# A change to a kernel

A Trainium2 kernel in raw Bass. Each change is traced through the code before it is run; then its result is given, and at the end why.

## The inputs

From the reference program:

~~~python
kernel_name = 'mk_flamingo_gated_d1_seqx_r4_ab3ac4'
~~~

The reference program's inputs, by name, type and shape:

~~~text
x: float32 [4, 512, 512]
ctx_2048: float32 [4, 512, 512]
g_xattn: float32 [1]
g_ffn: float32 [1]
L0_ffn_Wg: float32 [512, 8]
L0_ffn_w1: float32 [8, 512, 2048]
L0_ffn_w2: float32 [8, 2048, 512]
~~~

## The kernel

This version passes the check below. Parts that the changes do not touch are left out, as marked.

~~~python
from contextlib import ExitStack
import concourse.bass as bass
from concourse import mybir
F32 = mybir.dt.float32
F16 = mybir.dt.float16
I32 = mybir.dt.int32
ALU = mybir.AluOpType
ACT = mybir.ActivationFunctionType
X = mybir.AxisListType.X
P = 128
B, T, D = 4, 512, 512
E, F = 8, 2048
S = B * T
C = 640
MT = T // P
NT = S // P
KD = D // P
NF = F // P
NS = C // P
WIDE = 512
FULL = WIDE // P
REST = C - WIDE
PART = 32
PARTS = REST // PART
ORDER = [0, 1, FULL, 2, 3]
EPS = 1e-5
FP8_MAX = 448.0
ACT_EPS, W_EPS = 1e-4, 1e-6
EXPONENT = 0x7F800000
TOP_MANTISSA = 0x00400000
SNAP = 2.0 ** 20
SNAP_MIN = 1.5 * 2.0 ** 14
W_TOP = 32.0
W_LEAST = 2.0 ** -100
GATE_SCALE = 2.0 ** 14
SKIP = 4096.0
def need(eng, sem, value):
    if not isinstance(value, int) or value > 0:
        eng.wait_ge(sem, value)
def alone(eng, sem):
    eng.sem_inc(sem, 1)
class Chain:
    def __init__(self, eng, sem, base, steps):
        self.eng, self.sem, self.base, self.steps, self.n = eng, sem, base, steps, 0
    def step(self, ins):
        ins.then_inc(self.sem, 1)
        self.n += 1
        self.eng.wait_ge(self.sem, self.base + self.n)
    def end(self):
        assert self.n == self.steps, (self.n, self.steps)
def build(nc, x, ctx_in, g_xattn, g_ffn, wg, w1, w2, out, xsplit):
    with ExitStack() as stack:
        def sb(name, shape, dt):
            return stack.enter_context(nc.sbuf_tensor(name, shape, dt))
        def ps(name, shape, dt):
            return stack.enter_context(nc.psum_tensor(name, shape, dt))
        def sem(name):
            return stack.enter_context(nc.semaphore(name))
# ... lines 59 to 69 left out
        KB = 256
        region = sb("region", [P, 102 * KB], F32)
        def cut(start_kib, kib, dt=F32):
            piece = region[:, start_kib * KB:(start_kib + kib) * KB]
            return piece if dt == F32 else piece.bitcast(dt)
        w2_split = cut(0, 32, F16).rearrange("p (h f d) -> p h f d", h=2, f=NF)
        hidden = cut(32, 40, F16).rearrange("p (h f c) -> p h f c", h=2, f=NF)
        xT = cut(72, 10, F16).rearrange("p (j c) -> p j c", j=2 * KD)
        x_slots = cut(82, 10, F16).rearrange("p (s c) -> p s c", s=NS)
        acc = cut(92, 10).rearrange("p (s d) -> p s d", s=NS)
        x_all = cut(0, 32).rearrange("p (i d) -> p i d", i=NT)
# ... lines 81 to 93 left out
        before = sb("before", [P, P], F16)
# ... lines 95 to 150 left out
        marks_ps = ps("marks_ps", [P, 512], F32)
        xT_ps = ps("xT_ps", [P, 2 * KD, P], F16)
        def products(f):
            return mm1[0][:, f % 2, :]
        rest1 = mm1[1][:, 0, :].rearrange("p (f c) -> p f c", f=NF)
        rest2 = mm1[1][:, 1, :]
        turn = [mm1[k // 2][:, k % 2, :] for k in range(KD)]
        prod = [mm2[0][:, :], mm2[1][:, :], xT_ps[:, :, :].rearrange("p j t -> p (j t)").bitcast(F32), marks_ps[:, :]]
        xT_banks = [xT_ps, mm2[0][:, :].bitcast(F16).rearrange("p (j t) -> p j t", j=2 * KD)]
        gates_ps = turn[0][0:E, :]
        logit_ps = turn[1][:, 0:MT * E].rearrange("p (m e) -> p m e", m=MT)
        within_ps = marks_ps[:, 0:NT * E].rearrange("p (i e) -> p i e", i=NT)
        total_ps = mm1[0][:, 0, 0:NT * E].rearrange("p (i e) -> p i e", i=NT)
        found_ps = marks_ps[:, 0:NS * 3].rearrange("p (s c) -> p s c", s=NS)
        names = """x_first x_rest ctx_landed consts_in w1_in0 w1_in1 w1_in2 w1_in3 w2_in0 w2_in1
        w2_in2 w2_in3 rows_out split_out split_free const_base consts tanh_ready
        x_up_ready x_upped c_up_ready c_upped x_rounded ln1 var1 std1_ready centred ctop ctop_all xq_ready cq_ready xT_turned cT_turned xqT_ready
        cqT_ready prod_done prod_read ln2 var2 std2_ready norm_scale xn_ready xn_hi split_ready
        xnT_turned xnT_ready gates_done gates_kept logits_done logits_read route exp_in exp_out chosen_ready counts_done loads_ready
        pool_passed dve_passed pe_passed picked onehot_ready found_done found_read idx_ready
        peak1_in peak1_out peak2_in peak2_out scale1_ready scale2_ready scaling
        peaked now_ready w1_hi w1_lo w2_hi w2_lo mm1_done hidden_hi hidden_done mm2_done combined
        turned_slots xT_ready rest_first rest_more rest_hi rest_lo rest2_done rest2_read rest_sum""".split()
        q = {n: sem(n) for n in names}
        w1_in = [q[f"w1_in{k}"] for k in range(KD)]
        w2_in = [q[f"w2_in{k}"] for k in range(KD)]
        x_got = [sem(f"x_got{s}") for s in range(NS)]
        acc_got = [sem(f"acc_got{s}") for s in range(NS)]
        rows_back = [sem(f"rows_back{s}") for s in range(NS)]
        LN1_STEPS, LN1_HEAD, LN2_STEPS = 19, 2, 7
        FIND_STEPS, SCALE_STEPS = 3, 3
        WF = NF // KD
        block = stack.enter_context(nc.Block())
        @block.sync
        def _(sp):
            sp.dma_start(x_all[:, 0:MT, :], x_t[:, 0:MT, :]).then_inc(q["x_first"], 16)
            sp.dma_start(cq.rearrange("p (m d) -> p m d", m=MT), ctx_t[0]).then_inc(q["ctx_landed"], 16)
            sp.dma_start(x_all[:, MT:NT, :], x_t[:, MT:NT, :]).then_inc(q["x_rest"], 16)
            def load_w1(e, after):
                for k in range(KD):
                    if after is not None:
                        sp.wait_ge(q["w1_lo"], after + k + 1)
                    sp.dma_start(w1_stage[:, k, :], w1_t[e, :, k, :]).then_inc(w1_in[k], 16)
            def load_w2(e, after):
                for k in range(KD):
                    if after is not None:
                        sp.wait_ge(q["w2_lo"], after + WF * (k + 1))
                    sp.dma_start(w2_stage[:, WF * k:WF * (k + 1), :],
                                 w2_t[e, :, WF * k:WF * (k + 1), :]).then_inc(w2_in[k], 16)
            def load_context(b):
                sp.wait_ge(q["cT_turned"], b * KD)
                sp.dma_start(cq.rearrange("p (m d) -> p m d", m=MT), ctx_t[b]).then_inc(q["ctx_landed"], 16)
            def store(b):
                sp.wait_ge(q["split_ready"], b + 1)
                sp.dma_start(out_t[b], x_all[:, bass.ds(b * MT, MT), :]).then_inc(q["rows_out"], 16)
                sp.dma_start(xsplit_t[b], xn_split.rearrange("p m h d -> p m (h d)")).then_inc(q["split_out"], 16)
                sp.wait_ge(q["split_out"], 16 * b + 16)
                sp.sem_inc(q["split_free"], 1)
            sp.sem_inc(q["split_free"], 1)
            load_context(1)
            load_w1(0, None)
            load_w2(0, None)
            with nc.sync.Fori(1, B - 1) as b:
                load_context(b + 1)
                store(b - 1)
            store(B - 2)
            store(B - 1)
            sp.wait_ge(x_got[NS - 1], 16)
            with nc.sync.Fori(0, E - 1) as e:
                load_w1(e + 1, e * KD)
                load_w2(e + 1, e * NF)
        @block.gpsimd
        def _(pool):
            pool.dma_start(wg_sb[:, :, :], wg_t).then_inc(q["consts_in"], 16)
            pool.dma_start(gains[:, 0:1], g_xattn.unsqueeze(0).broadcast_to([P, 1])).then_inc(q["consts_in"], 16)
            pool.dma_start(gains[:, 1:2], g_ffn.unsqueeze(0).broadcast_to([P, 1])).then_inc(q["consts_in"], 16)
            for t, v in ((ident32, 0.0), (ident16, 0.0), (before, 0.0), (ones16, 1.0), (lower_e, 0.0)):
                last = nc.gpsimd.memset(t[:], v)
            last.then_inc(q["const_base"], 1)
            pool.wait_ge(q["const_base"], 1)
            for t in (ident32, ident16):
                nc.gpsimd.affine_select(out=t[:, :], in_=t[:, :], compare_op=ALU.not_equal, fill=1.0, base=0,
                                        pattern=[[-1, P]], channel_multiplier=1)
            nc.gpsimd.affine_select(out=before[:, :], in_=before[:, :], compare_op=ALU.is_ge, fill=1.0, base=0,
                                    pattern=[[-1, P]], channel_multiplier=1)
            nc.gpsimd.affine_select(out=lower_e[:, :, :], in_=lower_e[:, :, :], compare_op=ALU.is_ge, fill=1.0,
                                    base=0, pattern=[[-1, E], [1, E]], channel_multiplier=0)
            nc.gpsimd.iota(slot_iota[:, :], [[1, C]], base=0, channel_multiplier=0,
                           allow_small_or_imprecise_dtypes=True)
            nc.gpsimd.iota(marks[:, :, :, 0], [[0, E], [P, NT]], base=1, channel_multiplier=1,
                           allow_small_or_imprecise_dtypes=True).then_inc(q["consts"], 1)
            def context_peaks(b):
                pool.wait_ge(q["ctop"], b + 1)
                alone(pool, q["pool_passed"])
                nc.gpsimd.partition_all_reduce(c_all[:, :], c_top[:, :], P,
                                               bass.bass_isa.ReduceOp.max).then_inc(q["ctop_all"], 1)
            def low_rows(b):
                pool.wait_ge(q["xn_hi"], b + 1)
                alone(pool, q["pool_passed"])
                nc.gpsimd.tensor_tensor(xn_split[:, :, 1, :], xn[:, :, :], xn_split[:, :, 0, :],
                                        ALU.subtract).then_inc(q["split_ready"], 1)
            def context_up(b):
                pool.wait_ge(q["c_up_ready"], b + 1)
                alone(pool, q["pool_passed"])
                parts = cq.rearrange("p (j d) -> p j d", d=P)
                nc.gpsimd.tensor_tensor(parts, parts, c_up[:, :].unsqueeze(2).broadcast_to([P, MT * KD, P]),
                                        ALU.mult).then_inc(q["c_upped"], 1)
            for b in range(2):
                context_peaks(b)
                context_up(b)
            with nc.gpsimd.Fori(1, B - 1) as b:
                context_peaks(b + 1)
                context_up(b + 1)
                low_rows(b - 1)
            def weight_peak(j, n):
                pool.wait_ge(q[f"peak{j + 1}_in"], n + 1)
                alone(pool, q["pool_passed"])
                nc.gpsimd.partition_all_reduce(peak_all[:, j:j + 1], peak[:, j:j + 1], P,
                                               bass.bass_isa.ReduceOp.max).then_inc(q[f"peak{j + 1}_out"], 1)
            def gather_x(n):
                pool.wait_ge(q["idx_ready"], n + 1)
                alone(pool, q["pool_passed"])
                for s in range(NS):
                    pool.indirect_dma_start(
                        x_slots[:, s, :], None, xsplit,
                        bass.IndirectOffsetOnAxis(ap=row_next[:, s:s + 1], axis=0)).then_inc(x_got[s], 16)
            def gather_acc():
                for s in range(NS):
                    pool.indirect_dma_start(
                        acc[:, s, :], None, out_rows,
                        bass.IndirectOffsetOnAxis(ap=row_next[:, s:s + 1], axis=0)).then_inc(acc_got[s], 16)
            def scatter(e, s):
                pool.wait_ge(q["combined"], e * NS + ORDER.index(s) + 2)
                alone(pool, q["pool_passed"])
                pool.indirect_dma_start(
                    out_rows, bass.IndirectOffsetOnAxis(ap=back_now[:, s:s + 1], axis=0), acc[:, s, :], None,
                    bounds_check=S - 1, oob_is_err=False).then_inc(rows_back[s], 16)
            low_rows(B - 2)
            weight_peak(0, 0)
            low_rows(B - 1)
            weight_peak(1, 0)
            pool.wait_ge(q["rows_out"], 16 * B)
            pool.wait_ge(q["split_out"], 16 * B)
            gather_x(0)
            gather_acc()
            with nc.gpsimd.Fori(0, E - 1) as e:
                weight_peak(0, e + 1)
                gather_x(e + 1)
                scatter(e, ORDER[0])
                weight_peak(1, e + 1)
                for s in ORDER[1:]:
                    scatter(e, s)
                for s in range(NS):
                    pool.wait_ge(rows_back[s], 16 * e + 16)
                    alone(pool, q["pool_passed"])
                gather_acc()
            for s in ORDER:
                scatter(E - 1, s)
            for s in range(NS):
                pool.wait_ge(rows_back[s], 16 * E)
        @block.tensor
        def _(pe):
            def turn_inputs(b):
                pe.wait_ge(q["cq_ready"], b + 1)
# ... lines 315 to 327 left out
            def attend(b):
                for m in range(MT):
                    need(pe, q["prod_read"], (b - 1) * MT + m + 1)
                    for k in range(KD):
                        mm = pe.matmul(prod[m], xqT[:, k, m * P:(m + 1) * P], cqT[:, k, :],
                                       start=(k == 0), stop=(k == KD - 1))
                    mm.then_inc(q["prod_done"], 1)
            def turn_logits(b):
                pe.wait_ge(q["gates_kept"], b + 1)
                alone(pe, q["pe_passed"])
                for m in range(MT):
                    mm = pe.transpose(logit_ps[:, m, :], gates[:, m * P:(m + 1) * P], ident32[0:E, 0:E])
                mm.then_inc(q["logits_done"], 1)
            def router(b, first=False):
                pe.wait_ge(q["xn_ready"], b + 1)
                for k in range(KD):
                    for m in range(MT):
                        mm = pe.transpose(turn[k][:, m * P:(m + 1) * P], xn[:, m, k * P:(k + 1) * P], ident32[:, :])
                    mm.then_inc(q["xnT_turned"], 1)
                pe.wait_ge(q["xnT_ready"], b * KD + KD)
                if not first:
                    turn_logits(b - 1)
                for k in range(KD):
                    mm = pe.matmul(gates_ps, wg_sb[:, k, :], xnT[:, k, :], start=(k == 0), stop=(k == KD - 1))
                mm.then_inc(q["gates_done"], 1)
            pe.wait_ge(q["consts"], 1)
            def logits_taken(b):
                pe.wait_ge(q["gates_kept"], b + 1)
                pe.wait_ge(q["logits_read"], b + 1)
# ... lines 357 to 360 left out
            pe.wait_ge(q["consts_in"], 48)
            router(0, first=True)
            with nc.tensor.Fori(2, B) as b:
                logits_taken(b - 2)
                turn_inputs(b)
                attend(b)
                router(b - 1)
            logits_taken(B - 2)
            router(B - 1)
            logits_taken(B - 1)
            turn_logits(B - 1)
            pe.wait_ge(q["chosen_ready"], 1)
            flat = chosen16[:, :, :].rearrange("p i e -> p (i e)")
            pe.matmul(marks_ps[:, 0:NT * E], before[:, :], flat, start=True, stop=True)
            pe.matmul(mm1[0][:, 0, 0:NT * E], ones16[:, :], flat, start=True, stop=True).then_inc(q["counts_done"], 1)
            def find(n, i):
                if i == 0:
                    pe.wait_ge(q["found_read"], n + 1)
                pe.wait_ge(q["onehot_ready"], n * NT + i + 1)
                for s in range(NS):
                    mm = pe.matmul(found_ps[:, s, :], onehot[:, i % 2, s * P:(s + 1) * P], marks_now[:, i, :],
                                   start=(i == 0 and s == 0), stop=(i == NT - 1), skip_group_check=True)
                mm.then_inc(q["found_done"], 1)
            def turn_slots(n, s, into=xT_ps, free=None):
                pe.wait_ge(x_got[s], 16 * n + 16)
                need(pe, q["xT_ready"], n * NS + s if free is None else free)
                for j in range(2 * KD):
                    mm = pe.transpose(into[:, j, :], x_slots[:, s, j * P:(j + 1) * P], ident16[:, :])
                mm.then_inc(q["turned_slots"], 1)
            for i in range(NT):
                find(0, i)
            for s in range(NS):
                turn_slots(0, s, xT_banks[s % 2], s - 1)
            PASSES = ((0, 0), (0, 1), (1, 0))
            def first_rest(c, step=None):
                start = WIDE + PART * c
                for f in range(NF):
                    for k in range(KD):
                        for wh, xh in PASSES:
                            mm = pe.matmul(rest1[:, f, :], w1_split[:, wh, k, f * P:(f + 1) * P],
                                           xT[:, xh * KD + k, bass.ds(start, PART)],
                                           start=(k == 0 and wh + xh == 0), stop=(k == KD - 1 and wh == 1))
                    if step is not None:
                        step(f)
                return mm
            def second(e, s, last, first=0, end=NF, extra=None):
                if first == 0:
                    pe.wait_ge(q["combined"], e * NS + (1 if s < 2 else ORDER.index(s - 2) + 2))
                for f in range(first, end):
                    if s == 0:
                        pe.wait_ge(q["w2_lo"], e * NF + f + 1)
                        pe.wait_ge(q["hidden_done"], e * NF + f + 3)
                    if not last and s >= 2 and f % 4 == 2:
                        n = (s - 2) * 4 + f // 4
                        if n < NS:
                            turn_slots(e + 1, n)
                    for hh, wh in PASSES:
                        mm = pe.matmul(mm2[s % 2][:, :], hidden[:, hh, f, s * P:(s + 1) * P], w2_split[:, wh, f, :],
                                       start=(f == 0 and hh + wh == 0), stop=(f == NF - 1 and hh == 1))
                if end == NF:
                    mm.then_inc(q["mm2_done"], 1)
            def bump(name):
                pe.matmul(rest2[:, 0:E], ident16[:, :], ones16[:, 0:E], start=True, stop=True).then_inc(q[name], 1)
            def no_rest(e, last):
                pe.wait_ge(q["rest2_read"], e + 1)
                bump("rest_first")
                for c in range(1, PARTS):
                    bump("rest_more")
                bump("rest2_done")
                second(e, 1, last)
            def some_rest(e, last):
                pe.wait_ge(q["rest_lo"], e * PARTS + 1)
                def with_second(f):
                    if f % 2 == 1:
                        second(e, 1, last, f // 2, f // 2 + 1)
                first_rest(0, with_second).then_inc(q["rest_first"], 1)
            def small_rest(e, last):
                pe.wait_ge(q["rest2_read"], e + 1)
                for c in range(1, PARTS):
                    bump("rest_more")
                second(e, 1, last, NF // 2, NF)
                pe.wait_ge(q["rest_lo"], e * PARTS + 2)
                for f in range(0, NF, PARTS):
                    for hh, wh in PASSES:
                        for g in range(PARTS):
                            mm = pe.matmul(rest2[PART * g:PART * (g + 1), :], hidden[:, hh, f + g, WIDE:WIDE + PART],
                                           w2_split[:, wh, f + g, :], start=(f == 0 and hh + wh == 0),
                                           stop=(f + PARTS >= NF and hh == 1))
                mm.then_inc(q["rest2_done"], 1)
            def large_rest(e, last):
                with nc.tensor.Fori(1, PARTS) as c:
                    pe.wait_ge(q["rest_lo"], e * PARTS + c + 1)
                    first_rest(c).then_inc(q["rest_more"], 1)
                second(e, 1, last, NF // 2, NF)
                pe.wait_ge(q["rest2_read"], e + 1)
                pe.wait_ge(q["rest_lo"], e * PARTS + PARTS + 1)
                for f in range(NF):
                    for hh, wh in PASSES:
                        mm = pe.matmul(rest2, hidden[:, hh, f, WIDE:C], w2_split[:, wh, f, :],
                                       start=(f == 0 and hh + wh == 0), stop=(f == NF - 1 and hh == 1))
                mm.then_inc(q["rest2_done"], 1)
            def expert(e, last):
                pe.wait_ge(q["w1_lo"], e * KD + KD)
                pe.wait_ge(q["xT_ready"], e * NS + NS)
                for f in range(NF):
                    pe.wait_ge(q["hidden_done"], e * NF + f + 1)
                    for k in range(KD):
                        for wh, xh in PASSES:
                            mm = pe.matmul(products(f), w1_split[:, wh, k, f * P:(f + 1) * P], xT[:, xh * KD + k, 0:WIDE],
                                           start=(k == 0 and wh + xh == 0), stop=(k == KD - 1 and wh == 1))
                    mm.then_inc(q["mm1_done"], 1)
                    if not last:
                        find(e + 1, f)
                    if f == 1:
                        load = pe.value_load(loads[0:1, bass.ds(e, 1)], min_val=0, max_val=S)
                second(e, 0, last)
                with pe.If(load <= WIDE):
                    no_rest(e, last)
                with pe.Else():
                    some_rest(e, last)
                    with pe.If(load <= WIDE + PART):
                        small_rest(e, last)
                    with pe.Else():
                        large_rest(e, last)
                second(e, 2, last)
                second(e, 3, last)
            pe.wait_ge(q["loads_ready"], 1)
            with nc.tensor.Fori(0, E - 1) as e:
                expert(e, False)
            expert(E - 1, True)
        @block.scalar
        def _(act):
            act.sem_inc(q["logits_read"], 1)
            def x_tile(b, m):
                return x_all[:, bass.ds(b * MT + m, 1), :].rearrange("p o d -> p (o d)")
            def split_w1(n, k):
                act.wait_ge(q["scale1_ready"], n + 1)
                nc.scalar.activation(w1_split[:, 0, k, :], w1_stage[:, k, :], ACT.Copy,
                                     scale=w_scale[:, 0:1]).then_inc(q["w1_hi"], 1)
            def copy_turned(b, turned, done, dst):
                for k in range(KD):
                    act.wait_ge(turned, b * KD + k + 1)
                    nc.scalar.activation(dst[:, k, :], turn[k], ACT.Copy).then_inc(done, 1)
            def centre(b):
                act.wait_ge(q["var1"], b + 1)
                nc.scalar.activation(std[:, :], var_eps[:, :], ACT.Sqrt).then_inc(q["std1_ready"], 1)
                for m in range(MT):
                    last = nc.scalar.activation(xq[:, m * D:(m + 1) * D], x_tile(b, m), ACT.Identity,
                                                bias=neg_mean[:, m:m + 1])
                last.then_inc(q["centred"], 1)
            def normalise(b):
                act.wait_ge(q["var2"], b + 1)
                nc.scalar.activation(std_b[:, :], var_eps2[:, :], ACT.Sqrt).then_inc(q["std2_ready"], 1)
                act.wait_ge(q["norm_scale"], b + 1)
                need(act, q["split_ready"], b)
                for m in range(MT):
                    last = nc.scalar.activation(xn[:, m, :], x_tile(b, m), ACT.Identity, bias=shift[:, m:m + 1],
                                                scale=rstd_b[:, m:m + 1])
                last.then_inc(q["xn_ready"], 1)
            def halve(b):
                act.wait_ge(q["split_free"], b + 1)
                act.wait_ge(q["xn_ready"], b + 1)
                nc.scalar.activation(xn_split[:, :, 0, :], xn[:, :, :], ACT.Copy).then_inc(q["xn_hi"], 1)
            def keep_gates(b):
                act.wait_ge(q["gates_done"], b + 1)
                nc.scalar.activation(gates, gates_ps, ACT.Copy).then_inc(q["gates_kept"], 1)
            def keep_logits(b):
                act.wait_ge(q["logits_done"], b + 1)
                nc.scalar.activation(logits[:, bass.ds(b * MT, MT), :], logit_ps, ACT.Copy).then_inc(q["logits_read"], 1)
            def up(b):
                act.wait_ge(q["x_up_ready"], b + 1)
                for j in range(MT * KD):
                    last = nc.scalar.activation(xq[:, j * P:(j + 1) * P], xq[:, j * P:(j + 1) * P], ACT.Copy,
                                                scale=x_up[:, j // KD, j % KD:j % KD + 1])
                last.then_inc(q["x_upped"], 1)
            def down(b):
                act.wait_ge(q["x_rounded"], b + 1)
                for j in range(MT * KD):
                    last = nc.scalar.activation(xq[:, j * P:(j + 1) * P], xq[:, j * P:(j + 1) * P], ACT.Copy,
                                                scale=x_deq[:, j // KD, j % KD:j % KD + 1])
                last.then_inc(q["xq_ready"], 1)
                copy_turned(b, q["xT_turned"], q["xqT_ready"], xqT)
            centre(0)
            up(0)
            act.wait_ge(q["consts_in"], 48)
            nc.scalar.activation(tanhs[:, :], gains[:, :], ACT.Tanh).then_inc(q["tanh_ready"], 1)
            down(0)
            centre(1)
            def keep(b):
                if b > 0:
                    keep_logits(b - 1)
                keep_gates(b)
# ... lines 553 to 556 left out
                down(b)
                normalise(b - 1)
                if b < B - 1:
                    centre(b + 1)
                halve(b - 1)
                if b < B - 1:
                    up(b + 1)
                copy_turned(b - 1, q["xnT_turned"], q["xnT_ready"], xnT)
            normalise(B - 1)
            keep(B - 2)
            copy_turned(B - 1, q["xnT_turned"], q["xnT_ready"], xnT)
            halve(B - 1)
            split_w1(0, 0)
            keep(B - 1)
            keep_logits(B - 1)
            split_w1(0, 1)
            act.wait_ge(q["exp_in"], 1)
            nc.scalar.activation(prob[:, :, :], prob[:, :, :], ACT.Exp).then_inc(q["exp_out"], 1)
            split_w1(0, 2)
            split_w1(0, 3)
            def copy_slots(n, s, bank=xT_ps):
                act.wait_ge(q["turned_slots"], n * NS + s + 1)
                nc.scalar.activation(xT[:, :, s * P:(s + 1) * P], bank[:, :, :], ACT.Copy).then_inc(q["xT_ready"], 1)
            for s in range(NS):
                copy_slots(0, s, xT_banks[s % 2])
            def expert(e, last):
                for f in range(NF):
                    act.wait_ge(q["mm1_done"], e * NF + f + 1)
                    nc.scalar.activation(hidden[:, 0, f, 0:WIDE], products(f), ACT.Relu).then_inc(q["hidden_hi"], 1)
                    if f == 0:
                        act.wait_ge(q["scale2_ready"], e + 1)
                    nc.scalar.activation(w2_split[:, 0, f, :], w2_stage[:, f, :], ACT.Copy,
                                         scale=w_scale[:, 1:2]).then_inc(q["w2_hi"], 1)
                for c in range(PARTS):
                    if c == 0:
                        act.wait_ge(q["rest_first"], e + 1)
                    else:
                        act.wait_ge(q["rest_more"], e * (PARTS - 1) + c)
                    act.wait_ge(q["rest_lo"], e * PARTS + c + 1)
                    nc.scalar.activation(hidden[:, 0, :, WIDE + PART * c:WIDE + PART * (c + 1)], rest1,
                                         ACT.Relu).then_inc(q["rest_hi"], 1)
                if not last:
                    for s in range(KD):
                        split_w1(e + 1, s)
                    for s in range(NS):
                        copy_slots(e + 1, s)
            with nc.scalar.Fori(0, E - 1) as e:
                expert(e, False)
            expert(E - 1, True)
        @block.vector
        def _(dve):
            V = nc.vector
            dve.sem_inc(q["hidden_done"], 2)
            dve.sem_inc(q["combined"], 1)
            dve.sem_inc(q["found_read"], 1)
            dve.sem_inc(q["rest_lo"], 1)
            dve.sem_inc(q["rest2_read"], 1)
            def x_tile(b, m):
                return x_all[:, bass.ds(b * MT + m, 1), :].rearrange("p o d -> p (o d)")
            def over(ap, n):
                return ap.unsqueeze(len(ap.shape)).broadcast_to(list(ap.shape) + [n])
            def blocks(ap):
                return ap.rearrange("p (j d) -> p j d", d=P)
            def round_fp8(ch, data, done=None):
                ch.step(V.tensor_scalar(snap.bitcast(I32), data.bitcast(I32), EXPONENT, TOP_MANTISSA,
                                        ALU.bitwise_and, ALU.bitwise_or))
                ch.step(V.tensor_scalar(snap, snap, SNAP, SNAP_MIN, ALU.mult, ALU.max))
                ch.step(V.tensor_tensor(data, data, snap, ALU.add))
                last = V.tensor_tensor(data, data, snap, ALU.subtract)
                if done is None:
                    ch.step(last)
                else:
                    last.then_inc(done, 1)
            def refine(ch, var, start, work, result):
                ch.step(V.reciprocal(work, start))
                ch.step(V.tensor_tensor(work, var, work, ALU.mult))
                ch.step(V.tensor_tensor(work, start, work, ALU.add))
                ch.step(V.reciprocal(work, work))
                ch.step(V.tensor_scalar(result, work, 2.0, None, ALU.mult))
            def context_top(b):
                dve.wait_ge(q["ctx_landed"], 16 * b + 16)
                V.tensor_reduce(c_top[:, :], blocks(cq), X, ALU.max, apply_absolute_value=True).then_inc(q["ctop"], 1)
            def statistics(b, landed):
                ch = Chain(dve, q["ln1"], b * LN1_STEPS, LN1_HEAD)
# ... lines 641 to 643 left out
                ch.step(last)
                alone(dve, q["dve_passed"])
                for m in range(MT):
                    last = V.bn_aggr(mv[:, m, :], bn[:, m, :])
# ... lines 648 to 651 left out
            def quantise(b):
# ... lines 653 to 662 left out
                ch.step(V.tensor_reduce(top.rearrange("p m k -> p (m k)"), blocks(xq), X, ALU.max,
                                        apply_absolute_value=True))
                ch.step(V.tensor_tensor(top, top, over(rstd[:, :], KD), ALU.mult))
                ch.step(V.tensor_scalar(x_safe[:, :, :], top, ACT_EPS, None, ALU.max))
# ... lines 667 to 676 left out
            def scale_context(b):
                for k in range(KD):
                    dve.wait_ge(q["cT_turned"], b * KD + k + 1)
                    V.tensor_tensor(blocks(cqT[:, k, :]), blocks(turn[k]), over(c_deq[:, :, k], P),
                                    ALU.mult).then_inc(q["cqT_ready"], 1)
            def residual(b, context=None):
# ... lines 683 to 687 left out
                dve.wait_ge(q["prod_read"], b * MT + MT)
                alone(dve, q["dve_passed"])
                for m in range(MT):
                    last = V.bn_stats(bn2[:, m, :], x_tile(b, m))
                ch.step(last)
                alone(dve, q["dve_passed"])
                for m in range(MT):
                    last = V.bn_aggr(mv2[:, m, :], bn2[:, m, :])
                ch.step(last)
                V.tensor_scalar(var_eps2[:, :], mv2[:, :, 1], EPS, None, ALU.add).then_inc(q["var2"], 1)
                if context is not None:
                    context_top(context)
                dve.wait_ge(q["std2_ready"], b + 1)
# ... lines 701 to 704 left out
            def w_peak(n, j):
                parts = (top1, top2)[j]
                V.tensor_reduce(peak[:, j:j + 1], parts[:, :], X, ALU.max).then_inc(q[f"peak{j + 1}_in"], 1)
            def w_scales(n, j, steps):
                ch = Chain(dve, q["scaling"], steps, SCALE_STEPS)
                dve.wait_ge(q[f"peak{j + 1}_out"], n + 1)
                u = unit[:, j:j + 1]
                ch.step(V.tensor_scalar(u, peak_all[:, j:j + 1], W_LEAST, None, ALU.max))
                ch.step(V.tensor_scalar(u.bitcast(I32), u.bitcast(I32), EXPONENT, None, ALU.bitwise_and))
                V.tensor_scalar(w_unscale[:, j:j + 1], u, 1.0 / W_TOP, None, ALU.mult)
                ch.step(V.reciprocal(w_scale[:, j:j + 1], u))
                V.tensor_scalar(w_scale[:, j:j + 1], w_scale[:, j:j + 1], W_TOP, None,
                                ALU.mult).then_inc(q[f"scale{j + 1}_ready"], 1)
                ch.end()
            def peak_w1(n, i):
                if i % (NF // KD) == 0:
                    dve.wait_ge(w1_in[i // (NF // KD)], 16 * n + 16)
                part = w1_stage[:, i // (NF // KD), :].rearrange("p (j f) -> p j f", j=NF // KD)[:, i % (NF // KD), :]
                return V.tensor_reduce(top1[:, i:i + 1], part, X, ALU.max, apply_absolute_value=True)
            def peak_w2(n, k):
                dve.wait_ge(w2_in[k], 16 * n + 16)
                return V.tensor_reduce(top2[:, k:k + 1], w2_stage[:, WF * k:WF * (k + 1), :].rearrange(
                    "p f d -> p (f d)"), X, ALU.max, apply_absolute_value=True)
            def low_w1(n, k):
                dve.wait_ge(q["w1_hi"], n * KD + k + 1)
                V.scalar_tensor_tensor(w1_split[:, 1, k, :], w1_stage[:, k, :], w_scale[:, 0:1], w1_split[:, 0, k, :],
                                       ALU.mult, ALU.subtract).then_inc(q["w1_lo"], 1)
# ... lines 732 to 798 left out
            def pick(n, steps):
                V.tensor_copy(slot_now[:, :], slots[:, bass.ds(n, 1), :].rearrange("p o i -> p (o i)"))
                V.tensor_copy(marks_now[:, :, :].rearrange("p i c -> p (i c)"),
                              marks[:, bass.ds(n, 1), :, :].rearrange("p o i c -> p (o i c)")).then_inc(q["picked"], 1)
                dve.wait_ge(q["picked"], steps)
            def onehot_tile(n, i, free):
                if free is not None:
                    dve.wait_ge(q["found_done"], free)
                V.tensor_scalar(onehot[:, i % 2, :], slot_iota[:, :], slot_now[:, i:i + 1], None,
                                ALU.is_equal).then_inc(q["onehot_ready"], 1)
# ... lines 809 to 830 left out
            def expert(e, last):
                n = e + 1
                if not last:
                    pick(n, e + 4)
                    onehot_tile(n, 0, n * NT - 1)
                for f in range(NF):
                    if not last and f + 1 < NT:
                        onehot_tile(n, f + 1, n * NT + f)
                    dve.wait_ge(q["hidden_hi"], e * NF + f + 1)
# ... lines 840 to 842 left out
                    V.scalar_tensor_tensor(w2_split[:, 1, f, :], w2_stage[:, f, :], w_scale[:, 1:2],
                                           w2_split[:, 0, f, :], ALU.mult, ALU.subtract).then_inc(q["w2_lo"], 1)
                    if not last:
                        ins = peak_w1(n, f)
                        if f == NF - 1:
# ... lines 848 to 850 left out
                def combine(s):
                    dve.wait_ge(q["mm2_done"], e * FULL + s + 1)
                    V.scalar_tensor_tensor(acc[:, s, :], mm2[s % 2][:, :], gate_now[:, s:s + 1], acc[:, s, :],
                                           ALU.mult, ALU.add).then_inc(q["combined"], 1)
                def low_rest(c):
                    dve.wait_ge(q["rest_hi"], e * PARTS + c + 1)
                    piece = slice(WIDE + PART * c, WIDE + PART * (c + 1))
                    V.scalar_tensor_tensor(hidden[:, 1, :, piece], rest1, 0.0, hidden[:, 0, :, piece],
                                           ALU.max, ALU.subtract).then_inc(q["rest_lo"], 1)
                def combine_rest():
                    dve.wait_ge(q["rest2_done"], e + 1)
                    ch = Chain(dve, q["rest_sum"], e * PARTS, PARTS)
                    ch.step(V.scalar_tensor_tensor(acc[:, FULL, :], rest2, gate_rest[:, 1:2], acc[:, FULL, :],
                                                   ALU.mult, ALU.add))
                    for g in range(PARTS):
                        ins = V.scalar_tensor_tensor(acc[0:PART, FULL, :], rest2[PART * g:PART * (g + 1), :],
                                                     gate_rest[0:PART, 0:1], acc[0:PART, FULL, :], ALU.mult, ALU.add)
                        if g < PARTS - 1:
                            ch.step(ins)
                        else:
                            ins.then_inc(q["combined"], 1)
                    ch.end()
                    dve.wait_ge(q["combined"], e * NS + ORDER.index(FULL) + 2)
                    alone(dve, q["rest2_read"])
                for s in range(NS):
                    dve.wait_ge(acc_got[s], 16 * e + 16)
                ch = Chain(dve, q["now_ready"], e * 3, 3)
                V.tensor_copy(back_now[:, :], back_next[:, :])
                ch.step(V.tensor_scalar(gate_now[:, :], gate_next[:, :], w_unscale[:, 0:1], w_unscale[:, 1:2],
                                        ALU.mult, ALU.mult))
                ch.step(V.tensor_tensor(gate_rest[:, 0:1], gate_now[:, FULL:NS], is_small[:, bass.ds(e, 1)], ALU.mult))
                ch.step(V.tensor_tensor(gate_rest[:, 1:2], gate_now[:, FULL:NS], gate_rest[:, 0:1], ALU.subtract))
                ch.end()
                if not last:
                    read_list(n)
                    w_scales(n, 0, (e + 1) * 2 * SCALE_STEPS)
                    peak_w2(n, 0)
                    peak_w2(n, 1)
                combine(0)
                for c in range(PARTS):
                    low_rest(c)
                if not last:
                    peak_w2(n, 2)
                    peak_w2(n, 3).then_inc(q["peaked"], 1)
# ... lines 895 to 897 left out
                combine_rest()
                if not last:
                    low_w1(n, 0)
                    low_w1(n, 1)
                combine(2)
                if not last:
                    w_scales(n, 1, (e + 1) * 2 * SCALE_STEPS + SCALE_STEPS)
                    low_w1(n, 2)
                    low_w1(n, 3)
                combine(3)
            with nc.vector.Fori(0, E - 1) as e:
                expert(e, False)
            expert(E - 1, True)
_INS = ["x", "ctx_2048", "g_xattn", "g_ffn", "L0_ffn_Wg", "L0_ffn_w1", "L0_ffn_w2"]
def kernel(**inputs):
    import numpy as np
    import concourse.bacc as bacc
    from concourse.bass_utils import run_bass_kernel_spmd as run
    nc = bacc.Bacc("TRN2", target_bir_lowering=False, num_devices=1)
    arrays, args = {}, []
    for name in _INS:
        a = np.ascontiguousarray(inputs[name])
        arrays["in_" + name] = a
        args.append(nc.dram_tensor("in_" + name, a.shape, mybir.dt.from_np(a.dtype), kind="ExternalInput").ap())
    args.append(nc.dram_tensor("out_0", (B, T, D), F32, kind="ExternalOutput").ap())
    args.append(nc.dram_tensor("x_split", (S, 2 * D), F16, kind="Internal").ap())
# ... lines 924 to 926 left out
~~~

## The check

Each version is built for the chip and then run in the instruction-level simulator with its race detector on. The run must end, and the outputs must be finite and agree with the reference within bounds. A version can fail by a data race, a semaphore race, a deadlock, NaN or inf, wrong values, a read of memory that it has not written, or a refusal by the build. The simulator fills memory that was never written with NaN and refuses most reads of bytes that still belong to an earlier tile. The race detector takes semaphore waits and drains, with what follows from them, as order. Queue order serves between TensorE's matmuls and transposes, except in the row-tile case below; on another engine it does not order a compute instruction's write after an earlier compute instruction's read, whatever the distance. It also counts as data races, when nothing orders them, two engines on one PSUM bank and 32-partition quadrant, reads included; two matmuls from different row tiles of one tiling mode into one bank and quadrant; and two Pool instructions in which different Q7 cores both read or both write the same 16 partitions, the cores being counted from each operand's start partition. A wait on an engine's compute instruction covers its earlier compute instructions. Most reads of SBUF or PSUM bytes last written under another tensor's name are refused, padding included.

## Change 1, to the kernel above

~~~diff
--- before.py
+++ after.py
@@ -170,12 +170,13 @@
         pool_passed dve_passed pe_passed picked onehot_ready found_done found_read idx_ready
         peak1_in peak1_out peak2_in peak2_out scale1_ready scale2_ready scaling
         peaked now_ready w1_hi w1_lo w2_hi w2_lo mm1_done hidden_hi hidden_done mm2_done combined
-        turned_slots xT_ready rest_first rest_more rest_hi rest_lo rest2_done rest2_read rest_sum""".split()
+        turned_slots sp_passed rest_first rest_more rest_hi rest_lo rest2_done rest2_read rest_sum""".split()
         q = {n: sem(n) for n in names}
         w1_in = [q[f"w1_in{k}"] for k in range(KD)]
         w2_in = [q[f"w2_in{k}"] for k in range(KD)]
         x_got = [sem(f"x_got{s}") for s in range(NS)]
         acc_got = [sem(f"acc_got{s}") for s in range(NS)]
+        xT_in = [sem(f"xT_in{s}") for s in range(NS)]
         rows_back = [sem(f"rows_back{s}") for s in range(NS)]
         LN1_STEPS, LN1_HEAD, LN2_STEPS = 19, 2, 7
         FIND_STEPS, SCALE_STEPS = 3, 3
@@ -215,10 +216,23 @@
                 store(b - 1)
             store(B - 2)
             store(B - 1)
+            def turn_slots(n):
+                sp.wait_ge(q["mm1_done"], n * NF)
+                alone(sp, q["sp_passed"])
+                for s in range(NS):
+                    if s == FULL:
+                        sp.wait_ge(q["rest_first"], n)
+                        alone(sp, q["sp_passed"])
+                        sp.wait_ge(q["rest_more"], n * (PARTS - 1))
+                        alone(sp, q["sp_passed"])
+                    sp.wait_ge(x_got[s], 16 * n + 16)
+                    alone(sp, q["sp_passed"])
+                    sp.dma_start_transpose(xT[:, :, s * P:(s + 1) * P], x_slots[:, s, :]).then_inc(xT_in[s], 16)
             sp.wait_ge(x_got[NS - 1], 16)
             with nc.sync.Fori(0, E - 1) as e:
                 load_w1(e + 1, e * KD)
                 load_w2(e + 1, e * NF)
+                turn_slots(e + 1)
         @block.gpsimd
         def _(pool):
             pool.dma_start(wg_sb[:, :, :], wg_t).then_inc(q["consts_in"], 16)
@@ -267,8 +281,11 @@
                 alone(pool, q["pool_passed"])
                 nc.gpsimd.partition_all_reduce(peak_all[:, j:j + 1], peak[:, j:j + 1], P,
                                                bass.bass_isa.ReduceOp.max).then_inc(q[f"peak{j + 1}_out"], 1)
-            def gather_x(n):
+            def gather_x(n, first=False):
                 pool.wait_ge(q["idx_ready"], n + 1)
+                if not first:
+                    for s in range(NS):
+                        pool.wait_ge(xT_in[s], 16 * n)
                 alone(pool, q["pool_passed"])
                 for s in range(NS):
                     pool.indirect_dma_start(
@@ -291,7 +308,7 @@
             weight_peak(1, 0)
             pool.wait_ge(q["rows_out"], 16 * B)
             pool.wait_ge(q["split_out"], 16 * B)
-            gather_x(0)
+            gather_x(0, first=True)
             gather_acc()
             with nc.gpsimd.Fori(0, E - 1) as e:
                 weight_peak(0, e + 1)
@@ -381,16 +398,17 @@
                     mm = pe.matmul(found_ps[:, s, :], onehot[:, i % 2, s * P:(s + 1) * P], marks_now[:, i, :],
                                    start=(i == 0 and s == 0), stop=(i == NT - 1), skip_group_check=True)
                 mm.then_inc(q["found_done"], 1)
-            def turn_slots(n, s, into=xT_ps, free=None):
-                pe.wait_ge(x_got[s], 16 * n + 16)
-                need(pe, q["xT_ready"], n * NS + s if free is None else free)
+            def turn_slots(s, into):
+                pe.wait_ge(x_got[s], 16)
+                if s >= 2:
+                    pe.wait_ge(xT_in[s - 2], 16)
                 for j in range(2 * KD):
                     mm = pe.transpose(into[:, j, :], x_slots[:, s, j * P:(j + 1) * P], ident16[:, :])
                 mm.then_inc(q["turned_slots"], 1)
             for i in range(NT):
                 find(0, i)
             for s in range(NS):
-                turn_slots(0, s, xT_banks[s % 2], s - 1)
+                turn_slots(s, xT_banks[s % 2])
             PASSES = ((0, 0), (0, 1), (1, 0))
             def first_rest(c, step=None):
                 start = WIDE + PART * c
@@ -410,10 +428,6 @@
                     if s == 0:
                         pe.wait_ge(q["w2_lo"], e * NF + f + 1)
                         pe.wait_ge(q["hidden_done"], e * NF + f + 3)
-                    if not last and s >= 2 and f % 4 == 2:
-                        n = (s - 2) * 4 + f // 4
-                        if n < NS:
-                            turn_slots(e + 1, n)
                     for hh, wh in PASSES:
                         mm = pe.matmul(mm2[s % 2][:, :], hidden[:, hh, f, s * P:(s + 1) * P], w2_split[:, wh, f, :],
                                        start=(f == 0 and hh + wh == 0), stop=(f == NF - 1 and hh == 1))
@@ -430,6 +444,7 @@
                 second(e, 1, last)
             def some_rest(e, last):
                 pe.wait_ge(q["rest_lo"], e * PARTS + 1)
+                pe.wait_ge(xT_in[FULL], 16 * e + 16)
                 def with_second(f):
                     if f % 2 == 1:
                         second(e, 1, last, f // 2, f // 2 + 1)
@@ -461,7 +476,8 @@
                 mm.then_inc(q["rest2_done"], 1)
             def expert(e, last):
                 pe.wait_ge(q["w1_lo"], e * KD + KD)
-                pe.wait_ge(q["xT_ready"], e * NS + NS)
+                for s in range(FULL):
+                    pe.wait_ge(xT_in[s], 16 * e + 16)
                 for f in range(NF):
                     pe.wait_ge(q["hidden_done"], e * NF + f + 1)
                     for k in range(KD):
@@ -574,11 +590,10 @@
             nc.scalar.activation(prob[:, :, :], prob[:, :, :], ACT.Exp).then_inc(q["exp_out"], 1)
             split_w1(0, 2)
             split_w1(0, 3)
-            def copy_slots(n, s, bank=xT_ps):
-                act.wait_ge(q["turned_slots"], n * NS + s + 1)
-                nc.scalar.activation(xT[:, :, s * P:(s + 1) * P], bank[:, :, :], ACT.Copy).then_inc(q["xT_ready"], 1)
             for s in range(NS):
-                copy_slots(0, s, xT_banks[s % 2])
+                act.wait_ge(q["turned_slots"], s + 1)
+                nc.scalar.activation(xT[:, :, s * P:(s + 1) * P], xT_banks[s % 2][:, :, :],
+                                     ACT.Copy).then_inc(xT_in[s], 16)
             def expert(e, last):
                 for f in range(NF):
                     act.wait_ge(q["mm1_done"], e * NF + f + 1)
@@ -598,8 +613,6 @@
                 if not last:
                     for s in range(KD):
                         split_w1(e + 1, s)
-                    for s in range(NS):
-                        copy_slots(e + 1, s)
             with nc.scalar.Fori(0, E - 1) as e:
                 expert(e, False)
             expert(E - 1, True)
~~~

### Trace

1. Hunks in order.
 - Names: `xT_ready` goes, `sp_passed` comes. Five semaphores `xT_in[0..4]` are added.
 - SP: `turn_slots(n)` waits on `mm1_done`, `rest_first`, `rest_more` and `x_got[s]`, then transposes `x_slots[:, s, :]` into `xT` by DMA, adding 16 to `xT_in[s]`. It is called with n = 1..7.
 - Pool: `gather_x` waits for `xT_in[s] >= 16 * n` except at n = 0.
 - PE: `turn_slots(s, into)` serves only n = 0; the calls inside `second` go. `expert` waits on `xT_in[0..3]` and `some_rest` on `xT_in[FULL]`.
 - ACT: `copy_slots` becomes an inline loop for n = 0 with `then_inc(xT_in[s], 16)`; the copies in `expert` go.

2. Constants: C = 640, NS = 5, FULL = 4, PARTS = 4, NF = 16, KD = 4. `xT` is [128, 8, 640] fp16, 10 KiB; `x_slots` is [128, 5, 1024] fp16, 10 KiB. No buffer grows. Semaphores grow by five; the name list is about a hundred, plus 15 and these five, below the 256 on the core, of which some are reserved.

3. Is the new DMA legal? It is issued from SP, a hardware queue, which the Trainium skill's DMA page requires for a plain transpose. The destination is SBUF, dtype fp16, partition count 128 (a multiple of 16). Slot s starts 256*s bytes into an `xT` row, the j blocks are 1280 bytes apart and the base is at 72 KiB: all multiples of 32. Each partition's slot of `x_slots` is 2048 bytes. The source [128, 1024] transposes to 1024 rows, held as eight blocks of 128 partitions. Whether the builder takes the three-dimensional destination is not stated by the Trainium skill; element counts agree, 131072 on each side.

4. Is the layout the old one? The removed transpose wrote `into[:, j, :]` from `x_slots[:, s, j * P:(j + 1) * P]`, so xT[p, j, c] = x[c, 128j+p]. Cutting the 1024 transposed rows into 128-row blocks gives that mapping. DMA moves fp16 bits, so the high and low halves stay exact.

5. Do two transpose streams overlap? The DMA page warns of silent corruption between streams. All transposes come from SP's single stream; Pool's gathers are plain `indirect_dma_start` calls. That warning does not reach this code.

6. First trip, n = 0. PE transposes slots 0 to 4 into `xT_ps`, `mm2[0]`, `xT_ps`, `mm2[0]`, `xT_ps`. At s = 2, 3, 4 it waits for `xT_in[0]`, `[1]`, `[2]` to reach 16, the completion of the ACT copy that last read that bank. The next writer of `mm2[0]` is `second(0, 0)`; `expert` first waits on `xT_in[0..3]`, which includes the s = 3 copy. Nothing printed writes `xT_ps` after s = 4, so the absent `xT_in[4]` wait leaves no bank conflict.

7. Who guards the reads of `xT`? `products(f)` reads columns 0:512 after the four waits `16 * e + 16`. `first_rest` reads 512:640; its first call is in `some_rest`, after `pe.wait_ge(xT_in[FULL], 16 * e + 16)`, and `large_rest` runs only after `some_rest`. `no_rest` reads none of those columns.

8. Can the DMA overwrite `xT` too early? For n = 1, slots 0..3 wait `mm1_done >= 16`, all wide products of expert 0. Slot 4 adds `rest_first >= 1` and `rest_more >= 3`. In `no_rest` there is one `rest_first` bump and three `rest_more`; in the small case one and three; in the large case one and three from `Fori(1, PARTS)`, each on the last matmul of a `first_rest`. At n = 7 the values are 112, 7 and 21, so the counts hold in each branch.

9. Does the gather overwrite `x_slots` under a reader? Gather 1 waits for 16 on every `xT_in`; ACT's copies follow the PE transposes that read `x_slots`. Gather 4 waits for 64, reached only when DMA 3 has landed. In return DMA n waits `x_got[s] >= 16 * n + 16`, the full count.

10. Two kinds of producer share `xT_in[s]`: can a wait be met by the wrong one? ACT adds 16 once. DMA 1 on slot s needs gather 1, which Pool issues only after seeing 16. So ACT's increment precedes the DMA's, even for slot 4. DMA n+1 needs gather n+1, behind 16(n+1): one DMA per semaphore is in flight. PE's wait on slots 0..3 precedes the `mm1_done` that frees the next DMA; its slot 4 wait precedes `rest_first`.

11. The DMA page's rule to dedicate a semaphore and have it at 0 at first DMA use is not followed: `xT_in[s]` stands at 16 from ACT. The stated arithmetic, a jump of 16-k and then single steps, only adds, so 32 still means all landed. A compute increment of 16, against the usual 1, is another unusual form, and a builder check on either is not shown.

12. Can `rest_first` run ahead of SP's wait? In `no_rest` of expert n PE does not wait for slot 4, so `rest_first` may reach n+1 before SP tests n. All its increments come from PE in order, and the increment to n, with the `rest_more` wait, already proves the reads done. The waiting threshold is cumulative, as with `mm1_done`, where PE may lead ACT by a tile. The early value admits no unsafe DMA.

13. Is there a cycle? SP in trip e loads weights for e+1, then waits on expert e's products, rest bumps and gather e+1. Gather e+1 needs DMA e, already issued in trip e-1, and `idx_ready`, whose producer `read_list` is left out but untouched. Expert e needs weights loaded in trip e-1 (or the prologue) and `xT_in` from DMA e. DVE's peaks in expert e need only loads issued before `turn_slots(e + 1)`. No edge returns.

14. Last trip: SP's final call is `turn_slots(7)` and expert 7 consumes it. If that expert takes `no_rest`, slot 4's DMA has no waiter, but nothing printed reads or writes its bytes afterwards.

15. Ranking: no ordering fault was found. The riskiest access is SP's write of `xT` slot 4, closed by `sp.wait_ge(q["rest_more"], n * (PARTS - 1))` with `rest_first` and by `gather_x`'s wait on `xT_in`. Remaining doubt lies with builder acceptance of the 3-D transpose destination and the mixed semaphore. The forecast is a pass.

Verdict before the run: it passes the check (chance of passing: 69 in 100).

### Result

The version failed with a semaphore race.

~~~text
SemaphoreRace: The program ends on core 0 but no engine of the core is ordered after these semaphore increments. Wait for each on core 0 before the program ends (a plain Pool drain also waits for Pool's own DMAs):
  semaphore $205 xT_in4: SP (I-206) (incremented it to 128)
~~~

## Trying a fix

Step 14 found it: in `no_rest` of expert 7, slot 4's transpose has no waiter. ACT's 16 plus SP's seven transposes make the message's 128 on `xT_in4`. SP must wait for that total after its loop, whichever branch PE takes.

~~~diff
--- before.py
+++ after.py
@@ -234,4 +234,5 @@
                 load_w2(e + 1, e * NF)
                 turn_slots(e + 1)
+            sp.wait_ge(xT_in[FULL], 16 * E)
         @block.gpsimd
         def _(pool):
~~~

The wait for 16 * E = 128 counts every increment of `xT_in[4]`, so the final transpose is ordered before the end in each branch. Slots 0 to 3 already have PE's wait for 128 in expert 7. The wait follows the last DMA that it counts, so it closes no cycle. The message named only this semaphore; what remains is the comparison of values, where the block layout of the transposed `xT` could still be wrong. Chance of passing: 88 in 100.

The patched version passed the check.

The pass confirms that the last slot 4 transpose was the one unawaited DMA increment, and that the blocked transpose gives the right values in the simulator; the patched version was not run on a chip. The wait holds whichever branch expert 7 takes; only `no_rest` lacked one. It gives up nothing of the change: SP issues nothing after it. A wait in the last expert's `no_rest` would be another place.

## Why change 1 failed

The rule comes from the message: some engine must be ordered after each DMA's semaphore increment before the program ends, whether or not anyone reads the data. Before the change, `pe.wait_ge(q["xT_ready"], e * NS + NS)` stood ahead of the branch and covered slot 4 on every path.

Nothing printed reads those bytes after expert 7's `no_rest`. What a transpose still in flight at the end does on a chip is not settled by these runs.

The trace in hindsight. Step 14 reached the exact place: "slot 4's DMA has no waiter, but nothing printed reads or writes its bytes afterwards". It assumed that an unawaited completion matters only if something later touches the bytes. The check lists "a semaphore race" as a failure apart from a data race, which should have kept the suspicion open.

Step 10 said of PE that "its slot 4 wait precedes `rest_first`". That is false as a claim for every expert: `no_rest` bumps `rest_first` with no such wait, and there `gather_x`'s wait orders the next increment.

Step 15 then ranked builder acceptance of the transpose and the mixed semaphore as the remaining doubts. The patched version keeps both and passed.

To carry over. When a DMA's completion wait sits inside one branch of a runtime If, count the last increment against the waits on the other branch. Some engine must be ordered after every DMA's semaphore increment before the program ends, even if nobody reads the data.
